# A change to a kernel

A Trainium2 kernel in raw Bass. Each change is traced through the code before it is run; then its result is given, and at the end why.

## The inputs

From the reference program:

~~~python
kernel_name = 'mk_adaln_ffn_d2_seqx_r8_7a10b1'
~~~

The reference program's inputs, by name, type and shape:

~~~text
x: float32 [128, 32, 128]
cond_8: float32 [128, 8]
L0_cond_W_base: float32 [128, 128]
L0_cond_b_base: float32 [128]
L0_cond_As: float32 [8, 16, 128]
L0_cond_Bs: float32 [8, 128, 16]
L0_ffn_weight: float32 [128, 128]
L0_ffn_gamma: float32 [128]
L0_ffn_beta: float32 [128]
L1_cond_skill_gate: float32 [8, 128, 512]
L1_cond_skill_up: float32 [8, 128, 512]
L1_cond_skill_down: float32 [8, 512, 128]
L1_cond_shared_gate: float32 [128, 512]
L1_cond_shared_up: float32 [128, 512]
L1_cond_shared_down: float32 [512, 128]
L1_ffn_w_gate: float32 [384, 128]
L1_ffn_w_up: float32 [384, 128]
L1_ffn_w_down: float32 [128, 384]
~~~

## The kernel

This version passes the check below. Parts that the changes do not touch are left out, as marked.

~~~python
from contextlib import ExitStack
import concourse.bass as bass
from concourse import mybir
F32 = mybir.dt.float32
F32R = mybir.dt.float32r
BF16 = mybir.dt.bfloat16
I32 = mybir.dt.int32
I16 = mybir.dt.int16
U16 = mybir.dt.uint16
U32 = mybir.dt.uint32
ALU = mybir.AluOpType
ACT = mybir.ActivationFunctionType
X = mybir.AxisListType.X
ADD, SUB, MUL = ALU.add, ALU.subtract, ALU.mult
RMAX = bass.bass_isa.ReduceOp.max
T = 32
E = 8
NT = 70
NSLOT = 288
CH = 18
RM = 12582912.0
EARLY = 3
class Queue:
    def __init__(self, sem):
        self.sem, self.n, self.items = sem, 0, []
    def do(self, fn, *waits, sig=True):
        self.n += bool(sig)
        self.items.append((waits, fn, self.sem if sig else None, 1))
        return (self.sem, self.n)
    def dma(self, fn, sem, count, *waits):
        self.items.append((waits, fn, sem, 16))
        return (sem, 16 * count)
    def wait(self, *waits):
        self.items.append((waits, None, None, 0))
    def emit(self, eng):
        seen = {}
        for waits, fn, sem, by in self.items:
            for s, v in waits:
                if v > seen.get(s.name, 0):
                    eng.wait_ge(s, v)
                    seen[s.name] = v
            if fn is not None:
                ins = fn(eng)
                if sem is not None:
                    ins.then_inc(sem, by)
def program(nc, x, cond, Wb, bb, As, Bs, fw, gamma, beta, sg, su, sd, hg, hu, hd, wg, wu, wd, out):
    ctx = ExitStack()
    with ctx:
        base = 16512
        off = [base]
        def at(name, shape, dt, o=None):
            n = 2 if dt in (BF16, I16, U16) else 4
            for d in shape[1:]:
                n *= d
            n = (n + 31) // 32 * 32
            if o is None:
                o = off[0]
                off[0] += n
            assert o + n <= 229344, (name, o + n)
            return nc.alloc_sbuf_tensor_at(name, shape, dt, offset=o)
        def sem(name):
            return ctx.enter_context(nc.semaphore(name))
        ps = ctx.enter_context(nc.psum_tensor("ps", [128, 4096], F32))
        bank = [ps[:, 512 * i:512 * i + 512] for i in range(8)]
        X1h = at("X1h", [128, T, 128], F32R)
        X1l = at("X1l", [128, T, 128], F32R)
        identF = at("identF", [128, 128], F32)
        identR = at("identR", [128, 128], F32R)
        WQ = at("WQ", [128, 9, 128], F32)
        Pm = at("Pm", [128, NSLOT], F32R)
        S = at("S", [128, 192], F32)
# ... lines 72 to 77 left out
        WD = at("WD", [128, 2, E * 512], F32R)
        RB = off[0]
        xin = at("xin", [128, T, 128], F32)
        xnT = at("xnT", [128, T * 128], F32)
        xTh = at("xTh", [128, 3, 512], F32R)
        xTl = at("xTl", [128, 3, 512], F32R)
        hs = at("hs", [128, 2, 512], F32)
        sq = at("sq", [128, 2, 512], F32)
        wbr = at("wbr", [128, 128], F32)
        asr = at("asr", [128, 128], F32)
        bsr = at("bsr", [128, 128], F32)
        w2r = at("w2r", [128, 128], F32)
        fwr = at("fwr", [128, 128], F32)
        tneg = at("tneg", [128, 128], F32)
        tpos = at("tpos", [128, 128], F32)
        tsc = at("tsc", [128, 128], F32)
        ones = at("ones", [128, 128], F32)
        tri = at("tri", [128, 128], F32)
        ctr = at("ctr", [128, 128], F32)
        iof = at("iof", [128, NSLOT], F32)
        tmpP = at("tmpP", [128, NSLOT], F32)
        ioi = at("ioi", [128, NSLOT], I32, RB + 30720)
        etF = at("etF", [1, 72], F32)
        ST = at("ST", [128, 2, 8], F32)
        KC = at("KC", [128, 8], F32)
        stg = at("stg", [128, 4, 512], F32)
        WbTh = at("WbTh", [128, 128], F32R)
        WbTl = at("WbTl", [128, 128], F32R)
        AsTh = at("AsTh", [128, 128], F32R)
        AsTl = at("AsTl", [128, 128], F32R)
        BT = at("BT", [128, 128], F32)
        w2T = at("w2T", [128, 128], F32)
# ... lines 110 to 112 left out
        XW = CH * 128
# ... lines 114 to 123 left out
        SD = at("SD", [128, 2, 512], F32R, o + 67584)
        C = at("C", [128, T, 128], F32, R1)
# ... lines 126 to 132 left out
        U = at("U", [128, 3, 4096], F32, R1 + 49152)
        G = at("G", [128, 3, 4096], F32, RB)
# ... lines 135 to 143 left out
        UF = at("UF", [128, 6, 1024], F32, R1 + 73728)
# ... lines 145 to 147 left out
        yscr = nc.dram_tensor("yscr", (4 * NT, 4096), F32, kind="Internal").ap()
        pe, act, dve, pool, sp = (Queue(sem(n)) for n in ("s_pe", "s_act", "s_dve", "s_pool", "s_sp"))
        def tr(o_, i_, id_):
            return lambda e: e.transpose(o_, i_, id_)
        def mm(o_, l, r, start, stop):
            return lambda e: e.matmul(o_, l, r, start=start, stop=stop, skip_group_check=True)
        def cp(o_, i_):
            return lambda e: e.tensor_copy(o_, i_)
        def acp(o_, i_, func=ACT.Copy, **kw):
            return lambda e: e.activation(o_, i_, func, **kw)
        def tt(o_, a, b, op):
            return lambda e: e.tensor_tensor(o_, a, b, op)
        def ts(o_, a, s1, s2, op0, op1=ALU.bypass):
            return lambda e: e.tensor_scalar(o_, a, s1, s2, op0, op1)
        def stt(o_, a, s, b, op0, op1):
            return lambda e: e.scalar_tensor_tensor(out=o_, in0=a, scalar=s, in1=b, op0=op0, op1=op1)
        def red(o_, i_, op, absv=False):
            return lambda e: e.tensor_reduce(o_, i_, X, op, apply_absolute_value=absv)
        def split(src, hi, lo, *waits, free=()):
            a = act.do(acp(hi, src), *waits, *free)
            return a, dve.do(tt(lo, src, hi.bitcast(F32), SUB), a, *waits, *free)
        s_in = [sem(f"s_in{i}") for i in range(8)]
        s_stg = [sem(f"s_stg{i}") for i in range(4)]
        l_x, l_stg, stg_free = [], {}, {}
        def load_w(n):
            e_, m, b = n // 3, n % 3, n % 4
            src = (sg, su, sd)[m][e_]
            dst = stg[:, b, :]
            if m == 2:
                src, dst = src.rearrange("(c p) h -> p c h", p=128), dst.rearrange("p (c h) -> p c h", c=4)
            l_stg[n] = sp.dma(lambda e: e.dma_start(dst, src), s_stg[b], n // 4 + 1, *opt(stg_free, n - 4))
        def opt(d, k):
            return (d[k],) if k in d else ()
        l_cond = act.dma(lambda e: e.dma_start(S[:, 0:8], cond), s_in[0], 1)
        act.dma(lambda e: e.dma_start(asr[:, :], As.rearrange("e r c -> (e r) c")), s_in[1], 1)
        act.dma(lambda e: e.dma_start(bsr[:, :].rearrange("o (e r) -> o e r", e=E), Bs.rearrange("e o r -> o e r")), s_in[1], 2)
        l_w0 = act.dma(lambda e: e.dma_start(wbr[:, :], Wb), s_in[1], 3)
        def load_x(j):
            k = sem(f"s_x{j}")
            l_x.append(sp.dma(lambda e, j=j: e.dma_start(xin[:, 8 * j:8 * j + 8, :], x[:, 8 * j:8 * j + 8, :]), k, 1))
        load_x(0)
        load_w(0)
        load_w(1)
        load_x(1)
        sp.dma(lambda e: e.dma_start(fwr[:, :], fw), s_in[2], 1)
        sp.dma(lambda e: e.dma_start(S[:, 143:144], bb.rearrange("(n a) -> n a", a=1)), s_in[2], 2)
        load_x(2)
        sp.dma(lambda e: e.dma_start(S[:, 8:9], gamma.rearrange("(n a) -> n a", a=1)), s_in[2], 3)
        l_fw = sp.dma(lambda e: e.dma_start(S[:, 9:10], beta.rearrange("(n a) -> n a", a=1)), s_in[2], 4)
        load_x(3)
        load_w(2)
        load_w(3)
        pool.do(lambda e: e.memset(identF[:, :], 0.0))
        pool.do(lambda e: e.memset(ones[:, :], 1.0))
        k_io8 = pool.do(lambda e: e.iota(ioi[:, :], pattern=[[1, NSLOT]], base=0, channel_multiplier=0))
        k0 = pool.do(lambda e: e.memset(tri[:, :], 1.0))
        k_id = pool.do(lambda e: e.affine_select(out=identF[:, :], in_=identF[:, :], compare_op=ALU.not_equal, fill=1.0,
                                                 base=0, pattern=[[-1, 128]], channel_multiplier=1), k0)
        k_tri = pool.do(lambda e: e.affine_select(out=tri[:, :], in_=tri[:, :], compare_op=ALU.is_gt, fill=0.0,
                                                  base=0, pattern=[[1, 128]], channel_multiplier=-1), k0)
        k_ctr = pool.do(ts(ctr[:, :], identF[:, :], 1.0, -1.0 / 128, MUL, ADD), k_id)
        k_kc = pool.do(lambda e: e.memset(KC[:, 0:4], -0.5))
        k_kd = pool.do(lambda e: e.memset(KC[:, 4:5], 1.0 / 128))
        nw = 0
        def split_w(count):
            nonlocal nw
            for n in range(nw, min(nw + count, 3 * E)):
                e_, m, b = n // 3, n % 3, n % 4
                ws = slice(512 * e_, 512 * e_ + 512)
                hi, lo = ((WMh[m][:, ws], WMl[m][:, ws]) if m < 2 else (WD[:, 0, ws], WD[:, 1, ws]))
                a = act.do(acp(hi, stg[:, b, :]), l_stg[n])
                stg_free[n] = pool.do(tt(lo, stg[:, b, :], hi.bitcast(F32), SUB), a)
                if n + 4 < 3 * E:
                    load_w(n + 4)
                nw = n + 1
        tok = {}
        def route():
            b = dve.do(lambda e: e.tensor_reduce(S[:, 12:13], S[:, 0:8], X, ALU.max, negate=True), l_cond)
            c_e = act.do(acp(S[:, 16:24], S[:, 0:8], ACT.Exp, bias=S[:, 12:13], scale=1.0, accum_out=S[:, 13:14]), b)
            a = dve.do(ts(w2r[:, :].rearrange("b (e r) -> b e r", e=E),
                          S[:, 0:8].rearrange("b (e a) -> b e a", a=1).broadcast_to([128, E, 16]), 2.0, None, MUL), l_cond)
            p_ = pe.do(tr(bank[6][:, 384:512], w2r[:, :], identF[:, :]), a, k_id)
            tok["w2"] = dve.do(cp(w2T[:, :], bank[6][:, 384:512]), p_)
            d_ = dve.do(lambda e: e.reciprocal(S[:, 14:15], S[:, 13:14]), c_e)
            dve.do(cp(identR[:, :], identF[:, :]), k_id)
            tok["idR"] = (dve.sem, dve.n)
            d_ = dve.do(ts(S[:, 16:24], S[:, 16:24], S[:, 14:15], None, MUL), d_)
            a = dve.do(cp(iof[:, :], ioi[:, :]), k_io8)
            d_ = dve.do(lambda e: e.max(S[:, 24:32], S[:, 16:24]), d_)
            yield
            d_i = dve.do(lambda e: e.max_index(sidx[:, :], S[:, 24:32], S[:, 16:24]), d_)
            d_ = dve.do(tt(S[:, 32:33], S[:, 24:25], S[:, 25:26], ADD), d_)
            dve.do(cp(S[:, 40:42], sidx[:, 0:2]), d_i)
            d_ = dve.do(lambda e: e.reciprocal(S[:, 33:34], S[:, 32:33]), d_)
            d2 = (dve.sem, dve.n - 1)
            dve.do(ts(S[:, 48:56], iof[:, 0:8], S[:, 40:41], None, ALU.is_equal), d2)
            d_ = dve.do(ts(S[:, 34:36], S[:, 24:26], S[:, 33:34], None, MUL), d_)
            d3 = dve.do(ts(S[:, 56:64], iof[:, 0:8], S[:, 41:42], None, ALU.is_equal), d2)
            d_ = dve.do(ts(S[:, 36:38], S[:, 34:36], 1.0 - 1.0 / 12, None, MUL), d_)
            d4 = dve.do(tt(S[:, 64:72], S[:, 48:56], S[:, 56:64], ADD), d3)
            tok["w01"] = dve.do(stt(S[:, 38:40], S[:, 34:36], 1.0 / 12, S[:, 36:38], MUL, ADD), d_)
            pe.do(mm(bank[6][:, 0:8], tri[:, :], S[:, 64:72], True, True), d4, k_tri, sig=False)
            p_ = pe.do(mm(bank[6][:, 8:16], ones[:, :], S[:, 64:72], True, True))
            yield
            dve.do(cp(S[:, 72:80], bank[6][:, 0:8]), p_)
            d_ = dve.do(ts(S[:, 80:88], bank[6][:, 8:16], 0.25, 0.375, MUL, ADD), p_)
            yield
            d_ = dve.do(ts(S[:, 80:88], S[:, 80:88], RM, RM, ADD, SUB), d_)
            yield
            d_ = dve.do(cp(S[:, 88:96], S[:, 80:88]), d_)
            yield
            for i in range(1, E):
                d_ = dve.do(tt(S[:, 88 + i:89 + i], S[:, 87 + i:88 + i], S[:, 88 + i:89 + i], ADD), d_)
                yield
            d_ = dve.do(tt(S[:, 96:104], S[:, 88:96], S[:, 80:88], SUB), d_)
            d5 = dve.do(ts(etF[:, :], iof[0:1, 0:72], S[0:1, 88:89], None, ALU.is_ge))
            yield
            d_ = dve.do(stt(S[:, 96:104], S[:, 96:104], 4.0, S[:, 72:80], MUL, ADD), d_)
            for i in range(1, E - 1):
                yield
                d5 = dve.do(stt(etF[:, :], iof[0:1, 0:72], S[0:1, 88 + i:89 + i], etF[:, :], ALU.is_ge, ADD), d5)
                if i < 3:
                    k = 48 if i == 1 else 56
                    d_ = dve.do(tt(S[:, k:k + 8], S[:, k:k + 8], S[:, 96:104], MUL), d_)
                if i == 3:
                    d_ = dve.do(red(S[:, 42:44].rearrange("p (k a) -> p k a", a=1),
                                    S[:, 48:64].rearrange("p (k e) -> p k e", k=2), ADD), d_)
                if i == 4:
                    tok["sidx"] = dve.do(cp(sidx[:, 0:2], S[:, 42:44]), d_)
            yield
            dve.do(ts(tmpP[:, :], iof[:, :], S[:, 42:43], None, ALU.is_equal), d_)
            tok["et"] = dve.do(ts(etI[:, :], etF[:, :], 512.0, None, MUL), d5)
            yield
            tok["P"] = dve.do(stt(Pm[:, :], iof[:, :], S[:, 43:44], tmpP[:, :], ALU.is_equal, ADD), (dve.sem, dve.n))
            yield
            d_ = dve.do(red(S[:, 10:11], fwr[:, :], ADD, True), l_fw)
            yield
            p_ = pe.do(mm(bank[6][:, 16:17], ones[:, :], S[:, 10:11], True, True), d_)
            d_ = dve.do(ts(S[:, 44:45], bank[6][:, 16:17], 0.7 / 16384, None, MUL), p_)
            yield
            d6 = dve.do(ts(S[:, 45:46], S[:, 44:45], -1.0, None, MUL), d_)
            dve.do(ts(tpos[:, :], fwr[:, :], S[:, 44:45], None, ALU.is_gt), d_)
            yield
            d_ = dve.do(ts(tneg[:, :], fwr[:, :], S[:, 45:46], None, ALU.is_lt), d6)
            yield
            d7 = dve.do(tt(tsc[:, :], tpos[:, :], tneg[:, :], ADD), d_)
            d_ = dve.do(tt(tpos[:, :], tpos[:, :], tneg[:, :], SUB), d_)
            yield
            d7 = dve.do(red(S[:, 46:47], tsc[:, :], ADD), d7)
            yield
            d_ = dve.do(tt(tsc[:, :], tpos[:, :], fwr[:, :], MUL), d7)
            yield
            d_ = dve.do(red(S[:, 47:48], tsc[:, :], ADD), d_)
            yield
            pe.do(mm(bank[6][:, 18:20], ones[:, :], S[:, 46:48], True, True), d_, sig=False)
            p_ = pe.do(tr(bank[6][:, 128:256], tpos[:, :], identF[:, :]))
            d_ = dve.do(ts(S[:, 140:141], bank[6][:, 18:19], 1.0, None, ALU.max), p_)
            tok["tern"] = dve.do(cp(tern[:, :], bank[6][:, 128:256]), p_)
            yield
            d_ = dve.do(lambda e: e.reciprocal(S[:, 141:142], S[:, 140:141]), d_)
            yield
            tok["alpha"] = dve.do(tt(S[:, 142:143], S[:, 141:142], bank[6][:, 19:20], MUL), d_)
        routing = route()
        def fill(k=1):
            for _ in range(k):
                next(routing, None)
        d_rm = dve.do(lambda e: e.memset(S4[:, 36:37], RM))
        RMC = S4[:, 36:37]
        fill(1)
        pe.do(mm(bank[7][:, 0:128], wbr[:, :], ctr[:, :], True, True), l_w0, k_ctr, sig=False)
        pe.do(mm(bank[7][:, 256:384], bsr[:, :], ctr[:, :], True, True), sig=False)
        pe.do(mm(bank[7][:, 384:385], ctr[:, :], S[:, 143:144], True, True), l_fw, sig=False)
        p_ = pe.do(tr(bank[7][:, 128:256], asr[:, :], identF[:, :]), k_id)
        a_ws = {}
        for i, h_ in ((1, AsTh), (0, WbTh)):
            a_ws[i] = act.do(acp(h_[:, :], bank[7][:, 128 * i:128 * i + 128]), p_)
        a_bt = act.do(acp(BT[:, :], bank[7][:, 256:384]), p_)
        a_bc = act.do(acp(KC[:, 5:6], bank[7][:, 384:385]), p_)
        for i, h_, l_ in ((1, AsTh, AsTl), (0, WbTh, WbTl)):
            d_ws = dve.do(tt(l_[:, :], bank[7][:, 128 * i:128 * i + 128], h_[:, :].bitcast(F32), SUB), a_bc)
        d_gb = dve.do(tt(KC[:, 6:7], KC[:, 5:6], S[:, 8:9], MUL), a_bc, l_fw)
        A0, A1, AZ, AV, AR = (bank[0], bank[1]), bank[2], bank[3], bank[4], (bank[5], bank[7])
        a_xh, d_xl, d_hs, p_h, p_z, p_v, p_r = {}, {}, {}, {}, {}, {}, {}
        a_sq, a_zg, d_v, k_rs, d_xn, a_be, d_red = {}, {}, {}, {}, {}, {}, {}
        def cols(j):
            return slice(512 * j, 512 * j + 512)
        FILLS = (9, 7, 5, 4, 4, 4, 4, 4, 4, 4, 4)
        SPLITS = (1, 2, 2, 2, 3, 3, 3, 3, 2, 2, 1)
        for n in range(12):
            i = n
            if i < 8:
                for t in range(4):
                    p_ = pe.do(tr(A0[i % 2][:, 128 * t:128 * t + 128], xin[:, 4 * i + t, :], identF[:, :]),
                               l_x[i // 2], k_id, *opt(d_xl, i - 2), sig=(t == 3))
                a_xh[i] = act.do(acp(xTh[:, i % 3, :], A0[i % 2]), p_, *opt(p_z, i - 3))
                d_xl[i] = dve.do(tt(xTl[:, i % 3, :], A0[i % 2], xTh[:, i % 3, :].bitcast(F32), SUB), a_xh[i], *opt(p_z, i - 3))
            i = n - 4
            if 0 <= i < 8:
                a_be[i] = act.do(acp(xnT[:, cols(i)], xnT[:, cols(i)], ACT.Identity, bias=S[:, 9:10]), d_xn[i])
            i = n - 2
            if 0 <= i < 8:
                b = i % 3
                pe.do(mm(AZ, WbTh[:, :], xTh[:, b, :], True, False), a_ws[0], *opt(a_zg, i - 1), sig=False)
                pe.do(mm(AZ, WbTl[:, :], xTh[:, b, :], False, False), d_ws, sig=False)
                pe.do(mm(AZ, WbTh[:, :], xTl[:, b, :], False, False), sig=False)
                p_z[i] = pe.do(mm(AZ, BT[:, :], hs[:, i % 2, :], False, True), a_bt, d_hs[i])
                a_sq[i] = act.do(acp(sq[:, i % 2, :], AZ, ACT.Square, bias=KC[:, 5:6]), p_z[i], *opt(p_v, i - 2))
                a_zg[i] = act.do(acp(xnT[:, cols(i)], AZ, ACT.Identity, scale=S[:, 8:9], bias=KC[:, 6:7]), p_z[i], d_gb)
            fill(2)
            i = n - 1
            if 0 <= i < 8:
                b = i % 3
                pe.do(mm(A1, AsTh[:, :], xTh[:, b, :], True, False), a_xh[i], d_ws, *opt(d_hs, i - 1), sig=False)
                pe.do(mm(A1, AsTl[:, :], xTh[:, b, :], False, False), sig=False)
                p_h[i] = pe.do(mm(A1, AsTh[:, :], xTl[:, b, :], False, True), d_xl[i])
                d_hs[i] = dve.do(tt(hs[:, i % 2, :].rearrange("p (t b) -> p t b", t=4), A1.rearrange("p (t b) -> p t b", t=4),
                                    w2T[:, :].rearrange("p (a b) -> p a b", a=1).broadcast_to([128, 4, 128]), MUL),
                                 p_h[i], tok["w2"], *opt(p_z, i - 2))
            i = n - 4
            if 0 <= i < 8:
                d_red[i] = dve.do(red(S[:, 184 + i:185 + i], xnT[:, cols(i)], ALU.max, True), a_be[i])
            if n < 11:
                fill(FILLS[n] // 2)
            i = n - 2
            if 0 <= i < 8:
                for t in range(4):
                    p_v[i] = pe.do(mm(AV[:, t:t + 1], sq[:, i % 2, 128 * t:128 * t + 128], KC[:, 4:5], True, True),
                                   a_sq[i], k_kd, *opt(d_v, i - 1), sig=(t == 3))
                d_v[i] = dve.do(ts(ST[:, i % 2, 0:4], AV[:, 0:4], 1.0, 1e-5, MUL, ADD), p_v[i], *opt(k_rs, i - 2))
                k_rs[i] = pool.do(tt(ST[:, i % 2, 4:8], ST[:, i % 2, 0:4], KC[:, 0:4], ALU.pow), d_v[i], k_kc, *opt(p_r, i - 2))
            i = n - 3
            if 0 <= i < 8:
                B = AR[i % 2]
                for t in range(4):
                    p_r[i] = pe.do(mm(B[:, 128 * t:128 * t + 128], ST[:, i % 2, 4 + t:5 + t].broadcast_to([128, 128]),
                                      identF[:, :], True, True), k_rs[i], a_bc, d_ws, *opt(d_xn, i - 2), sig=(t == 3))
                d_xn[i] = dve.do(tt(xnT[:, cols(i)], B, xnT[:, cols(i)], MUL), p_r[i], a_zg[i])
            if n < 11:
                split_w(SPLITS[n])
                fill(FILLS[n] - FILLS[n] // 2)
            if n == 4:
                sp.dma(lambda e: e.dma_start(WQ[:, 0:3, :], wu.rearrange("(k p) h -> p k h", p=128)), s_in[3], 1)
                sp.dma(lambda e: e.dma_start(WQ[:, 3:6, :], wg.rearrange("(k p) h -> p k h", p=128)), s_in[3], 2)
                l_r9 = sp.dma(lambda e: e.dma_start(WQ[:, 6:9, :], wd.rearrange("p (k i) -> p k i", k=3)), s_in[3], 3)
        fill(100)
        act.do(acp(S[:, 11:12], S[:, 13:14], ACT.Gelu_apprx_tanh))
        k_wm = (pool.sem, pool.n)
        a_wm = (act.sem, act.n)
        d_w01, d_sidx, d_P, d_et, d_idR = tok["w01"], tok["sidx"], tok["P"], tok["et"], tok["idR"]
        d_ = dve.do(red(S[:, 180:181], S[:, 184:192], ALU.max), *d_red.values())
        def allmax(src, dst, d_):
            return pool.do(lambda e: e.partition_all_reduce(dst, src, 128, RMAX), d_)
        k_ = allmax(S[:, 180:181], S[:, 181:182], d_)
        d_ = dve.do(ts(S[:, 182:183], S[:, 181:182], 1e-8, 1.0 / 127, ALU.max, MUL), k_)
        dve.do(lambda e: e.reciprocal(S[:, 183:184], S[:, 182:183]), d_)
        d_sa = dve.do(tt(S[:, 180:181], S[:, 182:183], S[:, 142:143], MUL), d_)
        a_q, p_q, d_q, x_h, x_l, d_qt = {}, {}, {}, {}, {}, {}
        lastA = (pe.sem, pe.n), (act.sem, act.n)
        bx = 0
        fbx = {4: (), 5: (), 6: (), 7: ()}
        got = {("m", 0): []}
        def quant(j):
            c = slice(512 * j, 512 * j + 512)
            a_q[j] = act.do(acp(xnT[:, c], xnT[:, c], ACT.Identity, scale=S[:, 183:184], bias=RMC), d_sa, d_rm)
            d_qt[j] = dve.do(ts(qT[:, c], xnT[:, c], RM, None, SUB), a_q[j], *lastA)
        def product(j):
            c = slice(512 * j, 512 * j + 512)
            for t in range(4):
                p_ = pe.do(mm(bank[j % 4][:, 128 * t:128 * t + 128], qT[:, c][:, 128 * t:128 * t + 128], tern[:, :],
                              True, True), d_qt[j], *opt(d_q, j - 4), sig=(t == 3))
            p_q[j] = p_
        def add_x(j):
            xj = xin[:, 4 * j:4 * j + 4, :].rearrange("p t c -> p (t c)")
            xh = X1h[:, 4 * j:4 * j + 4, :].rearrange("p t c -> p (t c)")
            xl = X1l[:, 4 * j:4 * j + 4, :].rearrange("p t c -> p (t c)")
            d_q[j] = dve.do(stt(xj, bank[j % 4], S[:, 180:181], xj, MUL, ADD), p_q[j])
            x_h[j] = act.do(acp(xh, xj), d_q[j])
            x_l[j] = pool.do(tt(xl, xj, xh.bitcast(F32), SUB), x_h[j])
        def early(j, part):
            nonlocal bx
# ... lines 428 to 430 left out
            for t in range(4):
                p_ = pe.do(mm(bank[k][:, 72 * t:72 * t + 72], src[:, 4 * j + t, :], Pm[:, 0:72], True, True),
                           (x_h, x_l)[part][j], *fbx[k], *lastA, d_P, sig=(t == 3))
            o_ = xg[part][0][:, :].rearrange("p (s t) -> p t s", t=T)[:, 4 * j:4 * j + 4, :]
            i_ = bank[k][:, 0:288].rearrange("p (t s) -> p t s", s=72)
            d_ = dve.do(cp(o_, i_), p_, *lastA) if part else act.do(acp(o_, i_), p_, *lastA)
            fbx[k] = (d_,)
            got[("m", 0)].append(d_)
        reg = {}
        def expert_of(i):
            def ld(e):
                reg[i] = e.value_load(etI[0:1, i:i + 1], min_val=0, max_val=7 * 512)
            pe.items.append(((d_et,), ld, None, 0))
        expert_of(0)
        for j in range(13):
# ... lines 446 to 453 left out
            if 5 <= j:
                early(j - 5, 1)
        part1 = [(pool.sem, pool.n), (dve.sem, dve.n), (act.sem, act.n), (pe.sem, pe.n)]
        s_sh = [sem(f"s_sh{k}") for k in range(2)]
        k_s = {}
        for m in range(3):
            dst, src = stgB[:, m % 2, :], (hg, hu, hd)[m]
            if m == 2:
                dst, src = dst.rearrange("p (c h) -> p c h", c=4), src.rearrange("(c p) h -> p c h", p=128)
            l = sp.dma(lambda e, dst=dst, src=src: e.dma_start(dst, src), s_sh[m % 2], m // 2 + 1, *part1, *opt(k_s, m - 2))
            hi, lo = (SHh[m][:, :], SHl[m][:, :]) if m < 2 else (SD[:, 0, :], SD[:, 1, :])
            a = pool.do(ts(hi, stgB[:, m % 2, :], 1.0, 0.0, MUL, ADD), l, *part1)
            k_s[m] = pool.do(tt(lo, stgB[:, m % 2, :], hi.bitcast(F32), SUB), a)
        k_sh = k_s[2]
        def four_bits():
            Sb = S4[:, 0:36]
            w9 = WQ[:, :, :].rearrange("p k (q i) -> p (k q) i", i=32)
            def wide(c):
                return c.rearrange("p (q a) -> p q a", a=1).broadcast_to([128, 36, 32])
            d_ = dve.do(lambda e: e.tensor_reduce(Sb, w9, X, ALU.max, apply_absolute_value=True), l_r9)
            yield
            d_ = dve.do(ts(Sb, Sb, 1.0 / 7.0, 1e-12, MUL, ALU.max), d_)
            yield
            d_ = dve.do(lambda e: e.reciprocal(S[:, 104:140], Sb), d_)
            yield
            d_ = dve.do(tt(w9, w9, wide(S[:, 104:140]), MUL), d_)
            yield
            d_ = dve.do(ts(WQ[:, :, :], WQ[:, :, :], RM, RM, ADD, SUB), d_)
            yield
            tok["wq"] = dve.do(tt(w9, w9, wide(Sb), MUL), d_)
        BG, BU, BH, BY, BX = (bank[0], bank[1]), (bank[2], bank[3]), (bank[4], bank[5]), bank[6], bank[7]
# ... lines 485 to 491 left out
        def gather(key):
# ... lines 493 to 508 left out
            fX = (a,)
            got.setdefault(key, []).append(a)
        d_h, s_ht = {}, {}
        def gu(i):
# ... lines 513 to 518 left out
            for m, B in ((0, BG[b]), (1, BU[b])):
# ... lines 520 to 522 left out
                if m == 0:
                    a = act.do(acp(Gb[:, b, :], B, ACT.Gelu_apprx_tanh), p_, *opt(d_h, i - 2), *first)
                    fG[b] = (a,)
            d_h[i] = dve.do(tt(Hb[:, b, :], Gb[:, b, :], BU[b], MUL), p_, a, *fH[b])
# ... lines 527 to 529 left out
        def turn(i):
            b = i % 2
            for q in range(4):
                p_ = pe.do(tr(BH[b][:, 128 * q:128 * q + 128], Hb[:, b, 128 * q:128 * q + 128], identF[:, :]),
                           d_h[i], *fT[b], sig=(q == 3))
            fH[b] = (p_,)
            a = act.do(acp(HTh[:, b, :], BH[b]), p_, *fHT[b])
            s_ht[i] = dve.do(tt(HTl[:, b, :], BH[b], HTh[:, b, :].bitcast(F32), SUB), a)
            fT[b] = (s_ht[i],)
        s_y = [sem(f"s_y{k}") for k in range(4)]
        y_tok = [None] * 4
        def down(i):
# ... lines 542 to 553 left out
            d_ = dve.do(red(Yb[:, r, :].rearrange("p (n a) -> p n a", a=1),
                            BY[:, 0:256].rearrange("p (a n) -> p n a", a=2), ADD), p_, *fYb[r])
            y_tok[r] = sp.dma(lambda e, i=i, r=r: e.dma_start(
                yscr[4 * i:4 * i + 4, :].rearrange("s (t h) -> (s t) h", t=T), Yb[:, r, :]), s_y[r], i // 4 + 1, d_)
            fYb[r] = (y_tok[r],)
            fY = (d_,)
        d_hb, p_up, a_up = {}, {}, {}
        def shared_up(n):
# ... lines 562 to 565 left out
            for m, B in ((0, BG[b]), (1, BU[b])):
# ... lines 567 to 569 left out
                if m == 0:
                    a_up[n] = act.do(acp(Gb[:, b, :], B, ACT.Gelu_apprx_tanh), p_up[n], *opt(d_hb, n - 2),
                                     *opt(d_h, NT - 1), *opt(d_h, NT - 2))
                    fG[b] = (a_up[n],)
        for i in range(NT + 2):
# ... lines 575 to 588 left out
            elif i < NT:
                for j in range(4):
                    if units[("s", j)]:
                        gather(("s", j))
                        break
        moe_done = ((pe.sem, pe.n), (dve.sem, dve.n), (act.sem, act.n))
        s_g = sem("s_g")
        pool.wait(*y_tok, d_sidx, *moe_done)
        l_g = None
        for k, D in enumerate((G0, G1)):
            l_g = pool.dma(lambda e, k=k, D=D: e.indirect_dma_start(
                out=D[:, :, :].rearrange("p t c -> p (t c)"), out_offset=None, in_=yscr[:, :],
                in_offset=bass.IndirectOffsetOnAxis(ap=sidx[:, k:k + 1], axis=0)), s_g, k + 1)
# ... lines 602 to 604 left out
        def shared_hidden(n):
            d_hb[n] = dve.do(tt(HbS[:, n % 4, :], Gb[:, n % 2, :], BU[n % 2], MUL), p_up[n], a_up[n], *opt(h_lo, n - 4), *moe_done)
            fU[n % 2] = (d_hb[n],)
        def shared_split(n):
            j, q = n // 4, n % 4
            a = act.do(acp(HSh[:, j % 2, q, :], HbS[:, n % 4, :]), d_hb[n], *fHS[j % 2], *moe_done)
            h_lo[n] = (dve if n < 5 or n > 29 else pool).do(tt(HSl[:, j % 2, q, :], HbS[:, n % 4, :], HSh[:, j % 2, q, :].bitcast(F32), SUB), a)
        def flat(A, j, a=0, b=4):
            return A[:, 4 * j + a:4 * j + b, :].rearrange("p t c -> p (t c)")
        def weigh(j):
            k_g[j] = pool.do(ts(flat(G0, j), flat(G0, j), S[:, 38:39], 0.0, MUL, ADD), l_g, d_w01)
            d_k[j] = dve.do(stt(flat(G0, j), flat(G1, j), S[:, 39:40], flat(G0, j), MUL, ADD), k_g[j])
# ... lines 617 to 630 left out
        def turn_k(j):
            nonlocal fK
            for t in range(4):
                p_ = pe.do(tr(BH[1][:, 128 * t:128 * t + 128], G0[:, 4 * j + t, :], identF[:, :]), d_k[j], *fK, sig=(t == 3))
            if j < EARLY:
                d_y[j] = dve.do(tt(flat(C, j), BH[1], flat(C, j), ADD), p_, d_y[j])
                fK = (d_y[j],)
            else:
                a_k[j] = act.do(acp(flat(C, j), BH[1]), p_)
                fK = (a_k[j],)
        def largest_c(j):
            d_c.append(dve.do(red(S[:, 184 + j:185 + j], flat(C, j), ALU.max, True), d_y[j]))
        fK, a_k = moe_done, {}
        fYS = [(*fY, moe_done[1]), (*fY, moe_done[1])]
        def turn_wf(g_):
            nonlocal d_wf
            for q in range(3):
                p_ = pe.do(tr(BX[:, 128 * q:128 * q + 128], WQ[:, 3 * g_ + q, :], identF[:, :]), *fX, *opt(a_wf, g_ - 1),
                           *((d_wf,) if d_wf else ()), tok["wq"], *opt(d_hb, 15), sig=(q == 2))
            if g_ < 2:
                h_ = WFh[:, 3 * g_:3 * g_ + 3, :].rearrange("p k c -> p (k c)")
                l_ = WFl[:, 3 * g_:3 * g_ + 3, :].rearrange("p k c -> p (k c)")
            else:
                h_, l_ = WFd[:, :, 0, :], WFd[:, :, 1, :]
            src = BX[:, 0:384] if g_ < 2 else BX[:, 0:384].rearrange("p (k c) -> p k c", k=3)
            a_wf[g_], d_wf = split(src, h_, l_, p_)
        a_wf, d_wf = {}, None
        turns = {11: 0, 13: 1, 15: 2, 16: 3, 20: 4, 24: 5, 28: 6, 30: 7}
# ... lines 659 to 678 left out
        largest_c(7)
        end2 = [(pe.sem, pe.n), (act.sem, act.n), (dve.sem, dve.n), (pool.sem, pool.n)]
        act.do(acp(S[:, 11:12], S[:, 13:14], ACT.Sigmoid))
        MX, SX, IX, SU, IU, SG_, IG, SGQ, S2, I2, S3, I3, _, _, _, SXQ, SGR = range(48, 65)
        def col(k):
            return S[:, k:k + 1]
# ... lines 685 to 690 left out
        def quant_c(j):
            cs = slice(512 * j, 512 * j + 512)
            a = act.do(acp(C_i[:, cs], flat(C, j), ACT.Identity, scale=col(IX)), d_ix, *end2)
            if j % 2:
                k_ = pool.do(ts(flat(C, j), C_i[:, cs], 1.0, 0.0, MUL, ADD), a)
                a = act.do(acp(XCh[:, cs], C_i[:, cs]), a)
                d_xc[j] = pool.do(tt(XCl[:, cs], flat(C, j), XCh[:, cs].bitcast(F32), SUB), a, k_, *end2)
            else:
                a = pool.do(ts(XCh[:, cs], C_i[:, cs], 1.0, 0.0, MUL, ADD), a, *end2) if j else act.do(acp(XCh[:, cs], C_i[:, cs]), a)
                d_xc[j] = dve.do(tt(XCl[:, cs], C_i[:, cs], XCh[:, cs].bitcast(F32), SUB), a, *end2)
        bi = 0
        fb = {k: tuple(end2) for k in range(8)}
        dred = []
        def up_gate(w_, j):
# ... lines 705 to 707 left out
            for q in range(3):
                k = bi % 8
                B = bank[k]
# ... lines 711 to 715 left out
                fb[k] = (a,)
                dred.append(dve.do(red(S[:, m + q:m + q + 1], D[:, q, cs], ALU.max, True), a))
                bi += 1
        def scale_of(w_):
            k1 = 61 + w_
            d_ = dve.do(red(col(k1), S[:, 64 + 24 * w_:88 + 24 * w_], ALU.max), dred[-1])
            k_ = allmax(col(k1), col(MX), d_)
            sc, iv = (SU, IU) if w_ == 0 else (SG_, IG)
            d_ = dve.do(ts(col(sc), col(MX), col(SXQ), 1e-12, MUL, ALU.max), k_, d_sxq)
            d_ = dve.do(lambda e, iv=iv, sc=sc: e.reciprocal(col(iv), col(sc)), d_)
            return dve.do(tt(col(iv), col(iv), col(SX), MUL), d_)
# ... lines 727 to 730 left out
        for w_, j in order:
# ... lines 732 to 734 left out
            if (w_, j) == (0, 7):
                d_su = scale_of(0)
        endu = (pe.sem, pe.n)
        Uf = U[:, :, :].rearrange("p k n -> p (k n)")
        Gf = G[:, :, :].rearrange("p k n -> p (k n)")
        edge = (0, 256, 768, *range(1536, 11777, 1024), 12288)
        NP = len(edge) - 1
        def pc(p):
            return slice(edge[p], edge[p + 1])
        def part(A, k, p):
            return A[:, k, 0:edge[p + 1] - edge[p]]
        ON_POOL = (2, 4, 6, 8, 10)
        PIECES = (0, 1, 3, 2, 5, 4, 7, 6, 9, 8, 11, 10, 12, 13)
        THEN = {0: (0,), 1: (1,), 3: (3,), 5: (5, 2), 7: (7, 4), 9: (9, 6), 11: (11, 8), 12: (12,), 13: (10, 13)}
        k_f = {}
        k_u = {}
        def whole_u(p):
            k_u[p] = pool.do(ts(U_i[:, pc(p)], Uf[:, pc(p)], col(IU), 0.0, MUL, ADD), d_su, *opt(k_u, p - 1))
        for p in range(7):
            whole_u(p)
# ... lines 755 to 758 left out
        for n in range(NP + 1):
# ... lines 760 to 762 left out
            if 0 <= p < NP:
                a_s[p] = act.do(acp(part(tS, p % 4, p), G_i[:, pc(p)], ACT.Sigmoid, scale=col(SG_)), a_g[p], endu, *opt(k_t, p - 4))
                k_t[p] = pool.do(ts(part(t_i, p % 4, p), part(tS, p % 4, p), 65536.0, 0.0, MUL, ADD), a_s[p], *opt(d_y2, p - 4))
                d_y2[p] = dve.do(tt(Gf[:, pc(p)], G_i[:, pc(p)], part(t_i, p % 4, p), MUL), k_t[p], a_g[p])
                k = p + 5
# ... lines 768 to 794 left out
        def whole(j):
            xh = X1h[:, 4 * j:4 * j + 4, :].rearrange("p t c -> p (t c)").bitcast(F32)
            xl = X1l[:, 4 * j:4 * j + 4, :].rearrange("p t c -> p (t c)").bitcast(F32)
            k_x[j] = pool.do(tt(ob[:, j % 4, :], xh, xl, ADD), *opt(l_o, j - 4), endu)
        whole(0)
        whole(1)
# ... lines 801 to 803 left out
        d_s = dve.do(tt(col(I3), col(I3), col(62), MUL), d_)
        s_ob = [sem(f"s_ob{k}") for k in range(4)]
        o_, d_o = {}, {}
        def quant_o(j):
            cs = slice(512 * j, 512 * j + 512)
            for q in (slice(0, 1), slice(1, 2), slice(2, 3)) if j < 1 else (slice(0, 3),):
                a = act.do(acp(O_i[:, q, cs], G[:, q, cs], ACT.Identity, scale=col(I3)), d_s)
                if j % 2:
                    a = pool.do(ts(Oh[:, q, cs], O_i[:, q, cs], 1.0, 0.0, MUL, ADD), a)
                else:
                    a = act.do(acp(Oh[:, q, cs], O_i[:, q, cs]), a)
                o_[j] = dve.do(tt(Ol[:, q, cs], O_i[:, q, cs], Oh[:, q, cs].bitcast(F32), SUB), a)
        p_o = {}
        def down_o(j):
            for t in range(4):
                c1 = slice(512 * j + 128 * t, 512 * j + 128 * t + 128)
                z = ps[:, 1024 * (j % 4) + 256 * t:1024 * (j % 4) + 256 * t + 256]
                for q in range(3):
                    pe.do(mm(z.rearrange("p (a n) -> p a n", a=2), Oh[:, q, c1], WFd[:, q, :, :], q == 0, False),
                          o_[j], *opt(d_o, j - 4), sig=False)
                    p_o[j, t] = pe.do(mm(z[:, 0:128], Ol[:, q, c1], WFd[:, q, 0, :], False, q == 2), sig=(q == 2 and t % 2))
        def add_o(j):
            r = j % 4
            if j >= 2:
                whole(j)
            for t in (0, 2) if j == 7 else (0,):
                w = 2 if j == 7 else 4
                zz = ps[:, 1024 * r + 256 * t:1024 * r + 256 * (t + w)].rearrange("p (t a n) -> p a t n", a=2, n=128)
                o3 = ob[:, r, 128 * t:128 * (t + w)].rearrange("p (t n) -> p t n", n=128)
                d_ = dve.do(stt(o3, zz[:, 0], col(S3), o3, MUL, ADD), p_o[j, t + w - 1], k_x[j])
                d_o[j] = dve.do(stt(o3, zz[:, 1], col(S3), o3, MUL, ADD), d_)
                l_o[j] = sp.dma(lambda e, t=t, w=w, o3=o3: e.dma_start(out[:, 4 * j + t:4 * j + t + w, :], o3),
                                s_ob[r], j // 4 + 1 + (t > 0), d_o[j])
        for n in range(10):
# ... lines 838 to 841 left out
            if n >= 2:
                add_o(n - 2)
        sp.wait(*(l_o[j] for j in range(4, 8)))
        block = ctx.enter_context(nc.Block())
        @block.sync
        def _(e):
            sp.emit(e)
        @block.gpsimd
        def _(e):
            pool.emit(e)
        @block.scalar
        def _(e):
            act.emit(e)
        @block.vector
        def _(e):
            dve.emit(e)
        @block.tensor
        def _(e):
            pe.emit(e)
_INS = ['x', 'cond_8', 'L0_cond_W_base', 'L0_cond_b_base', 'L0_cond_As', 'L0_cond_Bs', 'L0_ffn_weight', 'L0_ffn_gamma',
        'L0_ffn_beta', 'L1_cond_skill_gate', 'L1_cond_skill_up', 'L1_cond_skill_down', 'L1_cond_shared_gate',
        'L1_cond_shared_up', 'L1_cond_shared_down', 'L1_ffn_w_gate', 'L1_ffn_w_up', 'L1_ffn_w_down']
def kernel(**inputs):
# ... lines 865 to 870 left out
    for name in _INS:
        a = _np.ascontiguousarray(inputs[name])
        arrays[f"in_{name}_dram"] = a
        args.append(nc.dram_tensor(f"in_{name}_dram", a.shape, _mybir.dt.from_np(a.dtype), kind="ExternalInput").ap())
    args.append(nc.dram_tensor("out_0_dram", (128, 32, 128), _mybir.dt.float32, kind="ExternalOutput").ap())
# ... lines 876 to 879 left out
~~~

## The check

Each version is built for the chip and then run in the instruction-level simulator with its race detector on. The run must end, and the outputs must be finite and agree with the reference within bounds. A version can fail by a data race, a semaphore race, a deadlock, NaN or inf, wrong values, a read of memory that it has not written, or a refusal by the build. The simulator fills memory that was never written with NaN and refuses most reads of bytes that still belong to an earlier tile.

## Change 1, to the kernel above

~~~diff
--- before.py
+++ after.py
@@ -179,22 +179,19 @@
         def opt(d, k):
             return (d[k],) if k in d else ()
         l_cond = act.dma(lambda e: e.dma_start(S[:, 0:8], cond), s_in[0], 1)
-        act.dma(lambda e: e.dma_start(asr[:, :], As.rearrange("e r c -> (e r) c")), s_in[1], 1)
-        act.dma(lambda e: e.dma_start(bsr[:, :].rearrange("o (e r) -> o e r", e=E), Bs.rearrange("e o r -> o e r")), s_in[1], 2)
-        l_w0 = act.dma(lambda e: e.dma_start(wbr[:, :], Wb), s_in[1], 3)
-        def load_x(j):
-            k = sem(f"s_x{j}")
-            l_x.append(sp.dma(lambda e, j=j: e.dma_start(xin[:, 8 * j:8 * j + 8, :], x[:, 8 * j:8 * j + 8, :]), k, 1))
-        load_x(0)
+        l_a0 = act.dma(lambda e: e.dma_start(asr[:, :], As.rearrange("e r c -> (e r) c")), s_in[1], 1)
+        act.dma(lambda e: e.dma_start(wbr[:, :], Wb), s_in[4], 1)
+        act.dma(lambda e: e.dma_start(bsr[:, :].rearrange("o (e r) -> o e r", e=E), Bs.rearrange("e o r -> o e r")), s_in[4], 2)
+        l_w0 = act.dma(lambda e: e.dma_start(S[:, 143:144], bb.rearrange("(n a) -> n a", a=1)), s_in[4], 3)
+        act.dma(lambda e: e.dma_start(S[:, 8:9], gamma.rearrange("(n a) -> n a", a=1)), s_in[5], 1)
+        l_gb = act.dma(lambda e: e.dma_start(S[:, 9:10], beta.rearrange("(n a) -> n a", a=1)), s_in[5], 2)
+        for a_, b_ in ((0, 4), (4, 8), (8, 16), (16, 24), (24, 32)):
+            k = sem(f"s_x{a_}")
+            l = sp.dma(lambda e, a_=a_, b_=b_: e.dma_start(xin[:, a_:b_, :], x[:, a_:b_, :]), k, 1)
+            l_x += [l] * ((b_ - a_) // 4)
         load_w(0)
         load_w(1)
-        load_x(1)
-        sp.dma(lambda e: e.dma_start(fwr[:, :], fw), s_in[2], 1)
-        sp.dma(lambda e: e.dma_start(S[:, 143:144], bb.rearrange("(n a) -> n a", a=1)), s_in[2], 2)
-        load_x(2)
-        sp.dma(lambda e: e.dma_start(S[:, 8:9], gamma.rearrange("(n a) -> n a", a=1)), s_in[2], 3)
-        l_fw = sp.dma(lambda e: e.dma_start(S[:, 9:10], beta.rearrange("(n a) -> n a", a=1)), s_in[2], 4)
-        load_x(3)
+        l_fw = sp.dma(lambda e: e.dma_start(fwr[:, :], fw), s_in[2], 1)
         load_w(2)
         load_w(3)
         pool.do(lambda e: e.memset(identF[:, :], 0.0))
@@ -246,6 +243,7 @@
             d_ = dve.do(ts(S[:, 36:38], S[:, 34:36], 1.0 - 1.0 / 12, None, MUL), d_)
             d4 = dve.do(tt(S[:, 64:72], S[:, 48:56], S[:, 56:64], ADD), d3)
             tok["w01"] = dve.do(stt(S[:, 38:40], S[:, 34:36], 1.0 / 12, S[:, 36:38], MUL, ADD), d_)
+            yield
             pe.do(mm(bank[6][:, 0:8], tri[:, :], S[:, 64:72], True, True), d4, k_tri, sig=False)
             p_ = pe.do(mm(bank[6][:, 8:16], ones[:, :], S[:, 64:72], True, True))
             yield
@@ -282,6 +280,7 @@
             yield
             d_ = dve.do(red(S[:, 10:11], fwr[:, :], ADD, True), l_fw)
             yield
+            yield
             p_ = pe.do(mm(bank[6][:, 16:17], ones[:, :], S[:, 10:11], True, True), d_)
             d_ = dve.do(ts(S[:, 44:45], bank[6][:, 16:17], 0.7 / 16384, None, MUL), p_)
             yield
@@ -298,6 +297,7 @@
             d_ = dve.do(tt(tsc[:, :], tpos[:, :], fwr[:, :], MUL), d7)
             yield
             d_ = dve.do(red(S[:, 47:48], tsc[:, :], ADD), d_)
+            yield
             yield
             pe.do(mm(bank[6][:, 18:20], ones[:, :], S[:, 46:48], True, True), d_, sig=False)
             p_ = pe.do(tr(bank[6][:, 128:256], tpos[:, :], identF[:, :]))
@@ -314,33 +314,35 @@
         d_rm = dve.do(lambda e: e.memset(S4[:, 36:37], RM))
         RMC = S4[:, 36:37]
         fill(1)
-        pe.do(mm(bank[7][:, 0:128], wbr[:, :], ctr[:, :], True, True), l_w0, k_ctr, sig=False)
-        pe.do(mm(bank[7][:, 256:384], bsr[:, :], ctr[:, :], True, True), sig=False)
-        pe.do(mm(bank[7][:, 384:385], ctr[:, :], S[:, 143:144], True, True), l_fw, sig=False)
-        p_ = pe.do(tr(bank[7][:, 128:256], asr[:, :], identF[:, :]), k_id)
-        a_ws = {}
-        for i, h_ in ((1, AsTh), (0, WbTh)):
-            a_ws[i] = act.do(acp(h_[:, :], bank[7][:, 128 * i:128 * i + 128]), p_)
-        a_bt = act.do(acp(BT[:, :], bank[7][:, 256:384]), p_)
-        a_bc = act.do(acp(KC[:, 5:6], bank[7][:, 384:385]), p_)
-        for i, h_, l_ in ((1, AsTh, AsTl), (0, WbTh, WbTl)):
-            d_ws = dve.do(tt(l_[:, :], bank[7][:, 128 * i:128 * i + 128], h_[:, :].bitcast(F32), SUB), a_bc)
-        d_gb = dve.do(tt(KC[:, 6:7], KC[:, 5:6], S[:, 8:9], MUL), a_bc, l_fw)
         A0, A1, AZ, AV, AR = (bank[0], bank[1]), bank[2], bank[3], bank[4], (bank[5], bank[7])
         a_xh, d_xl, d_hs, p_h, p_z, p_v, p_r = {}, {}, {}, {}, {}, {}, {}
         a_sq, a_zg, d_v, k_rs, d_xn, a_be, d_red = {}, {}, {}, {}, {}, {}, {}
+        a_ws, d_ws = {}, {}
         def cols(j):
             return slice(512 * j, 512 * j + 512)
-        FILLS = (9, 7, 5, 4, 4, 4, 4, 4, 4, 4, 4)
-        SPLITS = (1, 2, 2, 2, 3, 3, 3, 3, 2, 2, 1)
+        FILLS = (3, 3, 4, 4, 5, 5, 5, 5, 5, 5, 5)
+        SPLITS = (0, 1, 2, 3, 3, 3, 3, 3, 3, 2, 1)
         for n in range(12):
             i = n
             if i < 8:
                 for t in range(4):
                     p_ = pe.do(tr(A0[i % 2][:, 128 * t:128 * t + 128], xin[:, 4 * i + t, :], identF[:, :]),
-                               l_x[i // 2], k_id, *opt(d_xl, i - 2), sig=(t == 3))
+                               l_x[i], k_id, *opt(d_xl, i - 2), sig=(t == 3))
                 a_xh[i] = act.do(acp(xTh[:, i % 3, :], A0[i % 2]), p_, *opt(p_z, i - 3))
                 d_xl[i] = dve.do(tt(xTl[:, i % 3, :], A0[i % 2], xTh[:, i % 3, :].bitcast(F32), SUB), a_xh[i], *opt(p_z, i - 3))
+            if n == 0:
+                p_ = pe.do(tr(bank[7][:, 128:256], asr[:, :], identF[:, :]), l_a0)
+                a_ws[1] = act.do(acp(AsTh[:, :], bank[7][:, 128:256]), p_)
+                d_ws[1] = dve.do(tt(AsTl[:, :], bank[7][:, 128:256], AsTh[:, :].bitcast(F32), SUB), a_ws[1])
+            if n == 1:
+                p_ = pe.do(mm(bank[7][:, 0:128], wbr[:, :], ctr[:, :], True, True), k_ctr, d_ws[1])
+                a_ws[0] = act.do(acp(WbTh[:, :], bank[7][:, 0:128]), p_)
+                d_ws[0] = dve.do(tt(WbTl[:, :], bank[7][:, 0:128], WbTh[:, :].bitcast(F32), SUB), a_ws[0])
+                pe.do(mm(bank[7][:, 256:384], bsr[:, :], ctr[:, :], True, True), l_w0, d_ws[0], sig=False)
+                p_ = pe.do(mm(bank[7][:, 384:385], ctr[:, :], S[:, 143:144], True, True))
+                a_bt = act.do(acp(BT[:, :], bank[7][:, 256:384]), p_)
+                a_bc = act.do(acp(KC[:, 5:6], bank[7][:, 384:385]), p_)
+                d_gb = dve.do(tt(KC[:, 6:7], KC[:, 5:6], S[:, 8:9], MUL), a_bc, l_gb)
             i = n - 4
             if 0 <= i < 8:
                 a_be[i] = act.do(acp(xnT[:, cols(i)], xnT[:, cols(i)], ACT.Identity, bias=S[:, 9:10]), d_xn[i])
@@ -348,7 +350,7 @@
             if 0 <= i < 8:
                 b = i % 3
                 pe.do(mm(AZ, WbTh[:, :], xTh[:, b, :], True, False), a_ws[0], *opt(a_zg, i - 1), sig=False)
-                pe.do(mm(AZ, WbTl[:, :], xTh[:, b, :], False, False), d_ws, sig=False)
+                pe.do(mm(AZ, WbTl[:, :], xTh[:, b, :], False, False), d_ws[0], sig=False)
                 pe.do(mm(AZ, WbTh[:, :], xTl[:, b, :], False, False), sig=False)
                 p_z[i] = pe.do(mm(AZ, BT[:, :], hs[:, i % 2, :], False, True), a_bt, d_hs[i])
                 a_sq[i] = act.do(acp(sq[:, i % 2, :], AZ, ACT.Square, bias=KC[:, 5:6]), p_z[i], *opt(p_v, i - 2))
@@ -357,7 +359,7 @@
             i = n - 1
             if 0 <= i < 8:
                 b = i % 3
-                pe.do(mm(A1, AsTh[:, :], xTh[:, b, :], True, False), a_xh[i], d_ws, *opt(d_hs, i - 1), sig=False)
+                pe.do(mm(A1, AsTh[:, :], xTh[:, b, :], True, False), a_xh[i], d_ws[1], *opt(d_hs, i - 1), sig=False)
                 pe.do(mm(A1, AsTl[:, :], xTh[:, b, :], False, False), sig=False)
                 p_h[i] = pe.do(mm(A1, AsTh[:, :], xTl[:, b, :], False, True), d_xl[i])
                 d_hs[i] = dve.do(tt(hs[:, i % 2, :].rearrange("p (t b) -> p t b", t=4), A1.rearrange("p (t b) -> p t b", t=4),
@@ -380,7 +382,7 @@
                 B = AR[i % 2]
                 for t in range(4):
                     p_r[i] = pe.do(mm(B[:, 128 * t:128 * t + 128], ST[:, i % 2, 4 + t:5 + t].broadcast_to([128, 128]),
-                                      identF[:, :], True, True), k_rs[i], a_bc, d_ws, *opt(d_xn, i - 2), sig=(t == 3))
+                                      identF[:, :], True, True), k_rs[i], a_bc, d_gb, *opt(d_xn, i - 2), sig=(t == 3))
                 d_xn[i] = dve.do(tt(xnT[:, cols(i)], B, xnT[:, cols(i)], MUL), p_r[i], a_zg[i])
             if n < 11:
                 split_w(SPLITS[n])
~~~

### Trace

**1. Hunks in order.**
- Loads: `asr` stays on s_in[1] (count 1, `l_a0`). `wbr`, `bsr`, S[:,143] move to s_in[4] with counts 1, 2, 3 (`l_w0` is the third). gamma and beta go to s_in[5] on the ACT queue (`l_gb` is the second). x is loaded in five pieces with semaphores s_x0, s_x4, s_x8, s_x16, s_x24. `fwr` is alone on s_in[2] (`l_fw`, count 1).
- `route()`: three extra `yield`s, before the `tri` matmul, the `ones`/S[:,10:11] matmul and the S[:,46:48] matmul.
- The prologue block on bank[7] is removed. `d_ws` becomes a dict; FILLS and SPLITS change.
- Loop: `l_x[i]` replaces `l_x[i // 2]`; the bank[7] work returns at n == 0 and n == 1.
- Waits: AZ takes `d_ws[0]`, A1 takes `d_ws[1]`, and the AR broadcast matmuls take `d_gb`.

**2. x pieces.** The pieces have 4, 4, 8, 8, 8 rows of T, and `l_x += [l] * ((b_ - a_) // 4)` adds 1, 1, 2, 2, 2 entries, eight in all. Trip n=0 reads xin rows 0..3 and waits on s_x0 at 16. Trip 1 reads rows 4..7 and waits on s_x4. Trip 3 reads rows 12..15 with entry 3, the 8..16 piece. Trip 7 reads rows 28..31 with the 24..32 piece. `a_` and `b_` are bound as lambda defaults. Each semaphore carries one DMA, so 16 means landed.

**3. Shared DMA semaphores.** s_in[4] carries three DMAs; `l_w0` waits for 48, their total, so it covers all three. s_in[5] has two, and `l_gb` waits for 32. `l_fw` is now 16 with one DMA on s_in[2]. `l_a0` is 16 with one on s_in[1]. Every waited value is the full total, so the intermediate-count trap does not arise here. Among printed lines s_in[4] and s_in[5] have no other user.

**4. n == 0, `asr`.** `pe.do(tr(bank[7][:, 128:256], asr[:, :], identF[:, :]), l_a0)` waits for the `asr` load. Is identF ready? The four x transposes just before, on the same PE queue, waited on `k_id`, so that wait has been met. ACT then copies bank[7] to AsTh after `p_`, and DVE subtracts after `a_ws[1]`. PE, ACT and DVE are therefore serialised on bank 7.

**5. n == 1, `wbr`.** The line is `p_ = pe.do(mm(bank[7][:, 0:128], wbr[:, :], ctr[:, :], True, True), k_ctr, d_ws[1])`. Its operands are `wbr` (the second DMA on the ACT queue, s_in[4], count 1) and `ctr` (Pool). `k_ctr` covers `ctr`, and `d_ws[1]` covers bank 7. What covers `wbr`?

The return value of the `wbr` dma call is thrown away. The only token on s_in[4] is `l_w0`, and its first PE use is the next matmul: `pe.do(mm(bank[7][:, 256:384], bsr...), l_w0, d_ws[0], sig=False)`. That comes after this read in PE order. In the removed prologue, `l_w0` stood on the `wbr` matmul itself.

Could an earlier PE wait imply it? PE waits up to this point are:
- from `fill(1)` in route: `a` and `k_id`. `a` is the w2r write, which depends on `l_cond` (s_in[0]);
- from trips 0 and 1: l_x[0], l_x[1] (SP loads) and `k_id`;
- from n == 0: `l_a0` (s_in[1]);
- from fills in trip 0: `fill(2)` and then 3 // 2 = 1 and 2 more steps. These resume route after `e.max`; the `tri` matmul waits on `d4` and `k_tri`, which are DVE and Pool tokens from cond.

Next, the transitive paths. `d_ws[1]` depends on `a_ws[1]`, then on the transpose, then on l_x[0], k_id and `l_a0`. ACT issued the `wbr` DMA before `a_ws[1]`, but issue is not completion. No DVE instruction before `d_ws[1]` waits on s_in[4] or s_in[5]; `d_gb` with `l_gb` comes later. No ACT instruction waits on s_in[4].

`l_a0` reaching 16 says that `asr` landed, not that `wbr` did. The Trainium skill's DMA page states that two DMAs through the same engine are not ordered and that completion is not FIFO per issuing engine; the ordering available is the completion semaphore. So the DMA write of `wbr` and the PE read of `wbr` have nothing between them. If the DMA is late, the read also sees unwritten bytes. The missing order holds on every schedule.

**6. Rest of n == 1.** `bsr` waits on `l_w0`, and S[:,143] follows on the same PE queue after that wait. `d_ws[0]` holds the PE write to bank 7 until the DVE read is done. BT and KC[:,5:6] are copied on ACT after `p_`, whose signalling matmul is later than the `bsr` one. `d_gb` waits on `a_bc` and `l_gb`, so gamma is present.

**7. gamma and beta readers.** `a_zg` waits on `d_gb`, which covers S[:,8:9]. `a_be` reads S[:,9:10] after d_xn[i], which follows p_r[i], which waits on `d_gb` and so on `l_gb`. Ordered.

**8. Bank 7 as AR[1].** Its first use is i = 1 at n = 4. PE waits on `a_bc`; `a_bt` is earlier on the ACT queue, and the DVE readers finished before `l_w0`'s matmul through `d_ws[0]`. Closed.

**9. AZ and A1 weights.** At n = 1, A1 needs AsTh/AsTl, and `d_ws[1]` implies both. At n = 2, AZ needs WbTh (`a_ws[0]`), WbTl (`d_ws[0]`) and BT (`a_bt`). All these dict entries exist by then, since the n == 1 block precedes the uses.

**10. Yields and tables.** The added yields split no token expression that relies on `dve.n`; `d2 = (dve.sem, dve.n - 1)` still follows its instructions directly. `fill(100)` drains the rest. SPLITS sums to 0+1+2+18+2+1 = 24 = 3·E, with 11 entries. `fwr` is first read by the reduction that waits on `l_fw`, and the later DVE readers follow it. `tok["w2"]` is set by `fill(1)` before the loop.

**11. Weighing.** Everything moved keeps its order except `wbr`. Its load and its matmul at n == 1 share no semaphore path, whatever the timing. The race detector should meet this first. The forecast is failure by a data race on `wbr`.

Verdict before the run: it fails with a data race (chance of passing: 4 in 100).

### Result

The version failed with a data race.

~~~text
RaceCondition: Single-core race (core 0)
READ(wbr_70) without proper synchronization with prior op WRITE(wbr_70) that updates s_in4 to 16, but this READ only waited on s_in4 >= 0. The prior op is SDMA packets on HWDGE queue of Activation (qActDynamicHW) engines 0,1,2,3,4,5,6,7,8,9,10,11,12,13,14,15 (#2 on engine 0).
Prior Instruction I-701 : ACT DMACopy out=[dt.float32@wbr_70_set:[[128, 128], [1, 128]]] in=[dt.float32@in_L0_cond_W_base_dram_set:[[128, 128], [1, 128]]] queue=qActDynamicHW mode=Copy oob_is_err=True cce_op=AluOpType.bypass single_packet=False ant_dge_precooked=True  update:S[s_in4]+=16
Current Instruction I-3045 :  PE Matmult wait:S[s_pool]>=7 out=[dt.float32@ps_set+3584:[[4096, 128], [1, 128]]] in=[dt.float32@ctr_80_set:[[128, 128], [1, 128]], dt.float32@wbr_70_set:[[128, 128], [1, 128]]] start_tensor_calc=True stop_tensor_calc=True tile_size=(128, 128) tile_position=(0, 0)  update:S[s_pe]++1
~~~

## Trying a fix

Step 5 found this: I-701 is the `wbr` load that lifts s_in4 to 16, and I-3045 its matmul, waiting on s_pool>=7 alone. Step 5 found this too: because three loads share s_in[4], on that semaphore only 48, that is `l_w0`, proves `wbr` landed; the matmul can take that token.

~~~diff
--- before.py
+++ after.py
@@ -336,5 +336,5 @@
                 d_ws[1] = dve.do(tt(AsTl[:, :], bank[7][:, 128:256], AsTh[:, :].bitcast(F32), SUB), a_ws[1])
             if n == 1:
-                p_ = pe.do(mm(bank[7][:, 0:128], wbr[:, :], ctr[:, :], True, True), k_ctr, d_ws[1])
+                p_ = pe.do(mm(bank[7][:, 0:128], wbr[:, :], ctr[:, :], True, True), l_w0, k_ctr, d_ws[1])
                 a_ws[0] = act.do(acp(WbTh[:, :], bank[7][:, 0:128]), p_)
                 d_ws[0] = dve.do(tt(WbTl[:, :], bank[7][:, 0:128], WbTh[:, :].bitcast(F32), SUB), a_ws[0])
~~~

The matmul now waits for s_in4 at 48, the total of its three loads, so `wbr` has landed. Those loads wait on nothing, so no cycle arises, and the later `bsr` wait becomes redundant. `KC[:, 5:6]` for `a_sq` stays ordered: `d_gb` waits on `a_bc` before `d_hs[0]`, which `p_z[0]` awaits. A hidden fault in left-out lines is the remaining risk. Chance of passing: 92 in 100.

The patched version passed the check.

The patched version passed in the simulator and was not run on a chip. The run confirms the missing wait. The patch cures the race but adds more order than needed: the matmul now also waits for the `bsr` and `S[:, 143:144]` loads, giving up that overlap. The forecast's point about `KC[:, 5:6]` agrees with the printed order.

## Why change 1 failed

The deciding rule comes from the Trainium skill's DMA page: only the full completion count shows that a DMA has landed, and an intermediate count on a shared semaphore may be filled by parts of several DMAs. Before the change `l_w0` stood on this very matmul, and at count 3 on s_in[1] it covered `asr`, `bsr` and `wbr`. A chip would be exposed as well, since a late load gives stale weights; not run.

The trace in hindsight. The forecast was right, and by the real cause. Step 5 decided it.

Two details of step 5 are false, and neither bears on the verdict. `wbr` is the third DMA on the ACT queue, after the loads of S[:, 0:8] and `asr`, not the second. And `k_tri` does not come from cond: it is the token of the Pool `affine_select` on `tri`. The count of fills stands: route stops at its first `yield` in `fill(1)`, trip 0's five further steps carry it past the `tri` matmul, and none of those steps waits on s_in[4].

The patched version bears out steps 6 to 10, for the simulator only, with `l_w0` now waited for one matmul earlier.

To carry over. When loads are regrouped over semaphores and their wait moves from one instruction to a later one, check for each operand of the earlier instruction that a wait ordered before it proves that operand's own load complete. Where loads in flight share a semaphore, on that semaphore that takes the count of all of them.
